# A change to a kernel

A Trainium2 kernel in raw Bass. Each change is traced through the code before it is run; then its result is given, and at the end why.

## The inputs

From the reference program:

~~~python
kernel_name = 'mk_xattn_ffn_d2_seqx_r4_5bd88a'
~~~

The reference program's inputs, by name, type and shape:

~~~text
x: float32 [4, 1024, 256]
ctx_768: float32 [4, 64, 192]
L0_xattn_w_q: float32 [256, 1024]
L0_xattn_w_kv: float32 [192, 2048]
L0_xattn_w_out: float32 [1024, 256]
L0_xattn_b_out: float32 [256]
L0_ffn_w_gate: float32 [768, 256]
L0_ffn_w_up: float32 [768, 256]
L0_ffn_w_down: float32 [256, 768]
L1_xattn_Wq: float32 [256, 1024]
L1_xattn_Wk: float32 [192, 1024]
L1_xattn_Wv: float32 [192, 1024]
L1_xattn_Wo: float32 [1024, 256]
L1_xattn_bo: float32 [256]
L1_xattn_q_down: float32 [256, 32]
L1_xattn_q_up: float32 [32, 1024]
L1_xattn_q_alpha: float32 [1]
L1_xattn_k_down: float32 [192, 32]
L1_xattn_k_up: float32 [32, 1024]
L1_xattn_k_alpha: float32 [1]
L1_xattn_v_down: float32 [192, 32]
L1_xattn_v_up: float32 [32, 1024]
L1_xattn_v_alpha: float32 [1]
L1_xattn_o_down: float32 [1024, 32]
L1_xattn_o_up: float32 [32, 256]
L1_xattn_o_alpha: float32 [1]
L1_xattn_Wk_ipa: float32 [192, 1024]
L1_xattn_Wv_ipa: float32 [192, 1024]
L1_ffn_Wr: float32 [256, 8]
L1_ffn_br: float32 [8]
L1_ffn_W1: float32 [8, 256, 1024]
L1_ffn_b1: float32 [8, 1024]
L1_ffn_W2: float32 [8, 1024, 256]
L1_ffn_b2: float32 [8, 256]
~~~

## The kernel

This version passes the check below. Parts that the changes do not touch are left out, as marked.

~~~python
from contextlib import ExitStack
import concourse.bass as bass
from concourse import mybir
F32 = mybir.dt.float32
I16 = mybir.dt.int16
I32 = mybir.dt.int32
U16 = mybir.dt.uint16
U32 = mybir.dt.uint32
F16 = mybir.dt.float16
ALU = mybir.AluOpType
ACT = mybir.ActivationFunctionType
AX = mybir.AxisListType
RMAX = bass.bass_isa.ReduceOp.max
P = 128
B, S, D = 4, 1024, 256
T = B * S
NT = T // P
# ... lines 18 to 25 left out
FF, QB = 768, 32
# ... lines 27 to 30 left out
HT = HID // P
WN = D * HID // P
TR = 2 * P
CAP = T + TR
ROW = D + 4
# ... lines 36 to 51 left out
    def sb(self, name, shape, dt=F32):
        return self.ctx.enter_context(self.nc.sbuf_tensor(f"{self.tag}_{name}", shape, dt))
    def ps(self, name, shape, dt=F32):
        return self.ctx.enter_context(self.nc.psum_tensor(f"{self.tag}_{name}", shape, dt))
    def sem(self, name):
        sem = self.kept.enter_context(self.nc.semaphore(f"{self.tag}_{name}"))
        self.taken.append(sem)
        return sem
    def block(self):
        return self.ctx.enter_context(self.nc.Block())
def need(eng, sem, n):
    if not (isinstance(n, int) and n <= 0):
        eng.wait_ge(sem, n)
# ... lines 65 to 74 left out
def prepare_first(nc, tag, w, ctx_in, ctxT, ident, M, VW, unscale, x, x_res, stats, x_in, place):
    RING = 6
    OWN, KEYS = 2 + NP // 2, 2 * NP
    with Scope(nc, tag) as s:
# ... lines 79 to 97 left out
        def _(sp):
# ... lines 99 to 104 left out
            for g, sem in enumerate(x_in):
                sp.dma_start(x_res[:, PER * g:PER * g + PER, :],
# ... lines 107 to 109 left out
        def _(pool):
            nc.gpsimd.memset(ident[:, :], 0.0).then_inc(idz, 1)
            pool.wait_ge(idz, 1)
            nc.gpsimd.affine_select(out=ident[:, :], in_=ident[:, :], compare_op=ALU.not_equal, fill=1.0,
# ... lines 114 to 119 left out
        def _(pe):
# ... lines 121 to 131 left out
            for r in range(2):
                b = bank()
                nc.tensor.transpose(ring[:, b, 0:P], crow[:, r, 0:P], ident[:, :])
                nc.tensor.transpose(ring[0:C1, b, P:2 * P], crow[:, r, P:C], ident[:, :]).then_inc(made, 1)
            pe.wait_ge(q_in, 16)
            for g in range(NP // 2):
                b = bank()
                for i in range(2):
                    for t in range(2):
                        last = nc.tensor.transpose(ring[:, b, i * D + t * P:i * D + (t + 1) * P],
                                                   wq[:, t, (2 * g + i) * P:(2 * g + i + 1) * P], ident[:, :])
# ... lines 143 to 188 left out
        def _(dve):
            def statistics(t):
                if t % PER == 0:
                    dve.wait_ge(x_in[t // PER], 16)
                nc.vector.bn_stats(stats[:, t, :], x_res[:, t, :])
# ... lines 194 to 243 left out
def prepare_folded(nc, tag, fold, ident, M, VW, unscale, stats, mv, rstd, nmr):
# ... lines 245 to 247 left out
    with Scope(nc, tag) as s:
# ... lines 249 to 272 left out
        def _(pe):
# ... lines 274 to 281 left out
            for t in range(DT):
                last = nc.tensor.transpose(ring[0:RANK, b, t * P:(t + 1) * P], down[:, t, :], ident[:, :])
            last.then_inc(made, 1)
            for g in range(2):
                b = bank()
                for t in range(4):
                    last = nc.tensor.transpose(ring[0:RANK, b, t * P:(t + 1) * P], odown[:, 4 * g + t, :], ident[:, :])
                last.then_inc(made, 1)
            pe.wait_ge(moved, 1)
            for g in range(GB):
                b = bank()
                for i in range(2):
                    at = slice((2 * g + i) * P, (2 * g + i + 1) * P)
                    for t in range(DT):
                        part = ring[:, b, i * D + t * P:i * D + (t + 1) * P]
                        nc.tensor.matmul(part, wq[:, t, at], ident[:, :], start=True, stop=False)
# ... lines 298 to 322 left out
        def _(dve):
# ... lines 324 to 361 left out
            nc.vector.scalar_tensor_tensor(out=nmr[:, :], in0=mv[:, :, 0], scalar=-1.0, in1=rstd[:, :],
# ... lines 363 to 436 left out
def rstd_of(nc, tag, stats, mv, rstd, nmr=None):
    with Scope(nc, tag) as s:
# ... lines 439 to 442 left out
        def _(dve):
# ... lines 444 to 450 left out
            if nmr is not None:
                dve.wait_ge(c, 1)
                nc.vector.scalar_tensor_tensor(out=nmr[:, :], in0=mv[:, :, 0], scalar=-1.0, in1=rstd[:, :],
# ... lines 454 to 466 left out
def attention(nc, tag, groups, bias_in, x_res, mv, rstd, nmr, stats, ident, M, VW, unscale, experts_w=None, ssq=None, w1=None, totals=None,
# ... lines 468 to 471 left out
    with Scope(nc, tag) as s:
# ... lines 473 to 479 left out
        bias = s.sb("bias", [P, D])
# ... lines 481 to 494 left out
        if quant:
            NB = FF * D // (P * QB)
            qw = quant["w"]
            bam, bsc, brs = (s.sb(n, [P, 3, NB]) for n in ("bam", "bsc", "brs"))
# ... lines 499 to 503 left out
        def tile(buf, t):
            return buf[:, bass.ds(t, 1), :].rearrange("p o d -> p (o d)")
# ... lines 506 to 508 left out
        def _(sp):
            sp.dma_start(bias[:, :], bias_in.unsqueeze(0).to_broadcast([P, D])).then_inc(bias_s, 16)
# ... lines 511 to 514 left out
            def load_half(m, e, h):
# ... lines 516 to 518 left out
                sp.dma_start(half[b][:, :].rearrange("p (t n) -> p t n", n=src.shape[2]),
                             src[bass.ds(e, 1), h * rows:(h + 1) * rows, :].rearrange("o (t p) n -> p (o t) n", p=P)
# ... lines 521 to 540 left out
        def _(pe):
# ... lines 542 to 546 left out
            def turn_x(t, j):
# ... lines 548 to 550 left out
                for d in range(DT):
                    last = nc.tensor.transpose(ps_xT[:, d * P:(d + 1) * P], xn[:, j, d * P:(d + 1) * P], ident[:, :])
                last.then_inc(xT_r, 1)
            def scores(t, j):
# ... lines 555 to 560 left out
                for c in range(2):
                    for n, (d, (a, b)) in enumerate((d, p) for d in range(DT) for p in parts):
                        last = nc.tensor.matmul(ps_s[j][:, c * CH:(c + 1) * CH], a[:, d, :],
                                                b[:, d, bass.ds(off + c * CH, CH)],
                                                start=(n == 0), stop=(n == 3 * DT - 1))
                last.then_inc(sc_r, 1)
            def turn_probs(t, j):
                pe.wait_ge(prob_r, t + 1)
                for g in range(2):
                    need(pe, phi_r, 2 * (t - 1) + g + 1)
                    need(pe, plo_r, 2 * (t - 1) + g + 1)
                    for n in range(4 * g, 4 * g + 4):
                        last = nc.tensor.transpose(ps_p[:, n, :], sc[j][:, 2 * n:2 * n + 2, :], ident[:, :])
                    last.then_inc(pT_r, 1)
            def output(t, j):
# ... lines 576 to 580 left out
                for n in range(NP):
                    for i, (a, b) in enumerate(((pT_hi, v[0]), (pT_hi, v[1]), (pT_lo, v[0]))):
                        last = nc.tensor.matmul(ps_y[:, 0:D], a[j][:, n, :], b[:, bass.ds(off + n * D, D)],
# ... lines 584 to 600 left out
        def _(act):
            def norm(t, j):
                need(act, xT_r, t - 1)
                nc.scalar.activation(xn[:, j, :], tile(x_res, t), ACT.Identity, bias=nmr[:, bass.ds(t, 1)],
                                     scale=rstd[:, bass.ds(t, 1)]).then_inc(xn_r, 1)
# ... lines 606 to 621 left out
            def squares(e, m, h):
# ... lines 623 to 628 left out
                out = part[:, :] if m else w1[0][:, bass.ds(e, 1), h * (WN // 2):(h + 1) * (WN // 2)].rearrange("p a n -> p (a n)")
                nc.scalar.activation(out, part[:, :], ACT.Square, accum_out=ssq[:, bass.ds(2 * m * E + 2 * e + h, 1)]
                                     ).then_inc(ssq_r, 1)
            def high_w(e, h):
                act.wait_ge(scale_r, e + 1)
                nc.scalar.activation(w1[0][:, bass.ds(e, 1), h * (WN // 2):(h + 1) * (WN // 2)].rearrange("p a n -> p (a n)"),
# ... lines 635 to 663 left out
        def _(dve):
# ... lines 665 to 687 left out
            def residual(t):
                dve.wait_ge(y_r, t + 1)
                dve.wait_ge(xb_r, t + 1)
                nc.vector.scalar_tensor_tensor(out=tile(x_res, t), in0=ps_y[:, 0:D], scalar=unscale[:, 1:2],
                                               in1=tile(x_res, t), op0=ALU.mult, op1=ALU.add).then_inc(res_r, 1)
            def statistics(t):
                dve.wait_ge(res_r, t + 1)
                nc.vector.bn_stats(tile(stats, t), tile(x_res, t))
            def scale_of(e):
                dve.wait_ge(ssq_r, 4 * e + 3)
                nc.vector.tensor_tensor(bm[:, :], ssq[:, bass.ds(2 * e, 1)], ssq[:, bass.ds(2 * e + 1, 1)],
                                        ALU.add).then_inc(bm_r, 1)
            def total(e):
# ... lines 701 to 703 left out
                nc.vector.tensor_scalar(totals[:, bass.ds(e, 1)], ps_xT[:, D:D + 1], 1e-30, None, ALU.max).then_inc(chain, 1)
            def scale_a(e):
                dve.wait_ge(whi_r, 2 * e + 1)
                dve.wait_ge(chain, 3 * e + 1)
                nc.vector.tensor_scalar(scale1[:, :].bitcast(I32), totals[:, bass.ds(e, 1)].bitcast(I32), 24, 23,
# ... lines 709 to 715 left out
            def low_w(g, h):
                e = g - 1
                dve.wait_ge(whi_r, 2 * g + h)
                part = [w[:, bass.ds(e, 1), h * (WN // 2):(h + 1) * (WN // 2)].rearrange("p a n -> p (a n)") for w in w1]
                nc.vector.scalar_tensor_tensor(out=part[1], in0=half[h][:, :], scalar=scale1[:, 0:1], in1=part[0],
                                               op0=ALU.mult, op1=ALU.subtract).then_inc(wlo_r, 1)
            def levels(i, part):
                half = slice(part % 2 * NB // 2, (part % 2 + 1) * NB // 2)
                wi, am, sc, rs = qw[i][:, half, :], bam[:, i, half], bsc[:, i, half], brs[:, i, half]
                per = [P, NB // 2, QB]
# ... lines 726 to 793 left out
        def _(pool):
# ... lines 795 to 805 left out
            def add_bias(t):
                pool.wait_ge(xn_r, t + 1)
                nc.gpsimd.tensor_tensor(tile(x_res, t), tile(x_res, t), bias[:, :], ALU.add).then_inc(xb_r, 1)
# ... lines 809 to 822 left out
def quantise_input(nc, x_res, stats, mv, rstd, nmr, scale_x, inv, xT, ident, w, up, WgT, WuT, WdT):
    TC = CH // P
    NM = 9
    with Scope(nc, "qx") as s:
# ... lines 827 to 843 left out
        def _(act):
            def high(m):
                i, (hi, lo) = parts(m)
                act.wait_ge(made, m + 1)
                nc.scalar.activation(hi, banked(m), ACT.Copy, scale=up[:, i:i + 1]).then_inc(high_r, 1)
            def norm(g):
                need(act, t_r, g - 1)
                need(act, am_r, g - 1)
                for i in range(TC):
                    t = TC * g + i
                    last = nc.scalar.activation(xn[g % 2][:, i, :], x_res[:, t, :], ACT.Identity,
                                                bias=nmr[:, t:t + 1], scale=rstd[:, t:t + 1])
                last.then_inc(xn_r, 1)
            high(0)
            high(1)
            act.wait_ge(ve_r, 1)
            nc.scalar.activation(sd[:, :], ve[:, :], ACT.Sqrt).then_inc(sd_r, 1)
            high(2)
            act.wait_ge(nmr_r, 1)
            for g in range(NC):
                norm(g)
                if g + 3 < NM:
                    high(g + 3)
            for m in range(NC + 3, NM):
                high(m)
        @block.tensor
        def _(pe):
            def turn_w(m):
# ... lines 872 to 874 left out
                for a in range(2):
                    for b in range(2):
# ... lines 877 to 880 left out
                        last = nc.tensor.transpose(ring[:, m % 4, (2 * a + b) * P:(2 * a + b + 1) * P], blk, ident[:, :])
                last.then_inc(made, 1)
            def turn_x(g):
                pe.wait_ge(xn_r, g + 1)
                need(pe, e_r, g - 1)
                for d in range(DT):
                    for i in range(TC):
                        last = nc.tensor.transpose(ps[g % 2][:, d, i * P:(i + 1) * P],
                                                   xn[g % 2][:, i, d * P:(d + 1) * P], ident[:, :])
# ... lines 890 to 897 left out
        def _(dve):
# ... lines 899 to 920 left out
            nc.vector.scalar_tensor_tensor(out=nmr[:, :], in0=mv[:, :, 0], scalar=-1.0, in1=rstd[:, :],
# ... lines 922 to 940 left out
def gated_mlp(nc, x_res, stats, scale_x, inv, xT, xq, WgT, WuT, WdT, un, up_dram, gate, fold, l1, ctxT, room, used):
# ... lines 942 to 944 left out
    with Scope(nc, "gm") as s:
# ... lines 946 to 980 left out
        with Scope(nc, "gu") as z:
# ... lines 982 to 993 left out
            def _(pe):
                def half(w, h, c0, mm):
                    for o in range(h * HF, h * HF + HF):
                        n = 0
                        for d in range(DT):
                            for a, b in ((w[0], xq[0]), (w[1], xq[0]), (w[0], xq[1])):
                                last = nc.tensor.matmul(ps[:, o, :], a[:, d, o * P:(o + 1) * P], b[:, d, bass.ds(c0, CH)],
# ... lines 1001 to 1247 left out
                dve.wait_ge(gall, 1)
                nc.vector.tensor_scalar(sc[:, 6:7], sc[:, SU:SU + 1], sc[:, SP:SP + 1], None, ALU.mult).then_inc(c, 1)
                dve.wait_ge(c, 1)
                nc.vector.tensor_scalar(sc[:, 7:8], allr[:, 0:1], sc[:, 6:7], 1.0 / QACT, ALU.mult, ALU.mult).then_inc(c, 1)
                dve.wait_ge(c, 2)
                nc.vector.tensor_scalar(sc[:, 7:8], sc[:, 7:8], 1e-12, None, ALU.max).then_inc(c, 1)
                dve.wait_ge(c, 3)
                nc.vector.reciprocal(sc[:, IG:IG + 1], sc[:, 7:8]).then_inc(c, 1)
                dve.wait_ge(c, 4)
                nc.vector.tensor_scalar(sc[:, IG:IG + 1], sc[:, IG:IG + 1], sc[:, 6:7], None, ALU.mult)
                nc.vector.tensor_scalar(sc[:, 7:8], sc[:, 7:8], un[:, 2:3], None, ALU.mult)
            @block.gpsimd
            def _(pool):
                pool.wait_ge(gred, 1)
                nc.gpsimd.partition_all_reduce(allr[:, 0:1], red[:, 0:1], P, RMAX).then_inc(gall, 1)
        with Scope(nc, "gd") as z:
            lv_r, ohi_r, olo_r, mm, ev = (z.sem(n) for n in ("lv_r", "ohi_r", "olo_r", "mm", "ev"))
            lv = [x[:, :].bitcast(I16) for x in stg]
            hi = [xq[0][:, j, 0:FT * CH] for j in range(2)]
            lo = [xq[1][:, j, 0:FT * CH] for j in range(2)]
            block = z.block()
            TC = CH // P
            @block.gpsimd
            def _(pool):
                pool.wait_ge(lv_r, 4)
                nc.gpsimd.memset(fold["Kd"], 0.0).then_inc(fold["clear"], 1)
            @block.sync
            def _(sp):
                done = 0
                for dst, src, end in fold["in_order"]:
                    if -(-end // (FT * CH)) > done:
                        done = -(-end // (FT * CH))
                        sp.wait_ge(lv_r, done)
                    sp.dma_start(dst, src).then_inc(fold["in"], 16)
            @block.scalar
            def _(act):
                def whole(k):
                    need(act, olo_r, k - 1)
                    nc.scalar.activation(lv[k % 2], gate[:, k * FT * CH:(k + 1) * FT * CH], ACT.Copy,
                                         scale=sc[:, IG:IG + 1]).then_inc(lv_r, 1)
                def high(k):
                    act.wait_ge(lv_r, k + 1)
                    need(act, mm, TC * (k - 1))
                    nc.scalar.copy(hi[k % 2], lv[k % 2]).then_inc(ohi_r, 1)
                whole(0)
                for k in range(NC):
                    if k + 1 < NC:
                        whole(k + 1)
                    high(k)
            @block.vector
            def _(dve):
                def rest(k):
                    dve.wait_ge(ohi_r, k + 1)
                    nc.vector.tensor_tensor(lo[k % 2], lv[k % 2], hi[k % 2], ALU.subtract).then_inc(olo_r, 1)
                def residual(t):
                    dve.wait_ge(mm, t + 1)
                    nc.vector.scalar_tensor_tensor(out=x_res[:, t, :], in0=ps[:, t % TC, 0:D], scalar=sc[:, 7:8],
                                                   in1=x_res[:, t, :], op0=ALU.mult, op1=ALU.add).then_inc(ev, 1)
                def statistics(t):
                    dve.wait_ge(ev, t + 1)
                    nc.vector.bn_stats(stats[:, t, :], x_res[:, t, :])
                rest(0)
                for k in range(NC):
                    if k + 1 < NC:
                        rest(k + 1)
                    for t in range(TC * k, TC * k + TC):
                        residual(t)
                        if t:
                            statistics(t - 1)
                statistics(NT - 1)
            @block.tensor
            def _(pe):
                for k in range(NC):
                    pe.wait_ge(olo_r, k + 1)
                    for i in range(TC):
                        need(pe, ev, TC * (k - 1) + i + 1)
                        for o in range(FT):
                            at = slice(o * CH + i * P, o * CH + (i + 1) * P)
                            for n, (a, b) in enumerate(((hi, WdT[0]), (hi, WdT[1]), (lo, WdT[0]))):
                                last = nc.tensor.matmul(ps[:, i, 0:D], a[k % 2][:, at], b[:, o, :],
# ... lines 1328 to 1340 stand in the diff
        idx = s.sb("idx", [P, TK, 8], U32)
        idf = s.sb("idf", [P, TK, 2])
        oh = s.sb("oh", [P, 2, TK, E])
        ind, tot, incl = s.sb("ind", [P, TK, E]), s.sb("tot", [P, TK, E]), s.sb("incl", [P, TK, E])
        run = s.sb("run", [P, E])
        ones = s.sb("ones", [P, P])
# ... lines 1347 to 1353 stand in the diff
        bm, bmr = s.sb("bm", [P, 2, E]), s.sb("bmr", [P, 2, E])
        wpow = s.sb("wpow", [P, 2, E])
        wsc = s.sb("wsc", [P, 2, E])
        hp, hs = s.sb("hp", [P, E]), s.sb("hs", [P, E])
        pad = s.sb("pad", [P, ROW])
        ntf, nti, jump = s.sb("ntf", [P, E]), s.sb("nti", [P, E], I32), s.sb("jump", [P, E])
        cum = s.sb("cum", [P, E])
        tid = s.sb("tid", [P, NTL])
        ge = s.sb("ge", [P, NTL, E])
        tf = s.sb("tf", [P, 2, NTL])
        cnt = s.sb("cnt", [P, E], I32)
        ps_t = [s.ps(f"ps_t{j}", [P, CH]) for j in range(2)]
        ps_r = [s.ps(f"ps_r{j}", [P, CH]) for j in range(2)]
        ps_c = [s.ps(f"ps_c{j}", [P, CH]) for j in range(2)]
        (cst, xn_r, t_r, xt_r, sc_mm, sc_r, c, e_r, d_r, b1_t, b1_c, ind_r, rank_mm, cnt_r, padded,
# ... lines 1369 to 1375 stand in the diff
        CONSTS = 10
# ... lines 1377 to 1382 stand in the diff
                src = w["L1_ffn_W2"]
                rows = src.shape[1] // 2
                need(sp, wlo_r, q - NS + 1)
                sp.dma_start(stage[q % NS][:, :].rearrange("p (t n) -> p t n", n=src.shape[2]),
                             src[q // 2, (q % 2) * rows:(q % 2 + 1) * rows, :].rearrange("(t p) n -> p t n", p=P)
                             ).then_inc(half_in[q % NS], 16)
            for q in range(NS):
                load_half(q)
            for g in range(B):
                sp.dma_start(acc[g * S:(g + 1) * S, :].rearrange("(p t) d -> p t d", p=P),
                             x_res[:, g * NT // B:(g + 1) * NT // B, :]).then_inc(acc_in, 16)
            for q in range(NS, 2 * E):
                load_half(q)
            sp.wait_ge(cst, CONSTS)
            for q in range(TR // P):
                sp.dma_start(xs[E * CAP + q * P:E * CAP + (q + 1) * P, :], pad[:, :]).then_inc(padded, 16)
            sp.wait_ge(cnt_r, 1)
            for e in range(E):
                n = nc.sync.value_load(cnt[0:1, e:e + 1], min_val=0, max_val=T)
                for q in range(TR // P):
                    sp.dma_start(xs[bass.ds(n + (e * CAP + q * P), P), :], pad[:, :]).then_inc(padded, 16)
            sp.wait_ge(padded, 16 * (E + 1) * (TR // P))
            sp.wait_ge(acc_in, 16 * 4)
        @block.gpsimd
        def _(pool):
            g = nc.gpsimd
            g.iota(eid[:, :], pattern=[[1, E]], base=0, channel_multiplier=0,
                   allow_small_or_imprecise_dtypes=True).then_inc(cst, 1)
            g.iota(base[:, :], pattern=[[CAP, E]], base=0, channel_multiplier=0,
                   allow_small_or_imprecise_dtypes=True).then_inc(cst, 1)
            g.iota(tid[:, :], pattern=[[1, NTL]], base=0, channel_multiplier=0,
                   allow_small_or_imprecise_dtypes=True).then_inc(cst, 1)
            g.iota(tok[:, :].bitcast(I32), pattern=[[S, B], [1, NT // B]], base=0, channel_multiplier=NT // B).then_inc(cst, 1)
            g.memset(ones[:, :], 1.0).then_inc(cst, 1)
            g.memset(pad[:, 0:ROW - 1], 0.0).then_inc(cst, 1)
            g.iota(pad[:, ROW - 1:ROW].bitcast(I32), pattern=[[0, 1]], base=T, channel_multiplier=1).then_inc(cst, 1)
            g.memset(tri[:, :], 1.0).then_inc(cst, 1)
            pool.wait_ge(cst, 8)
            g.affine_select(out=tri[:, :], in_=tri[:, :], compare_op=ALU.is_gt, fill=0.0, base=0,
                            pattern=[[1, P]], channel_multiplier=-1).then_inc(cst, 1)
            g.memset(run[:, :], 0.0).then_inc(cst, 1)
            pool.wait_ge(bm_r, 1)
            g.partition_all_reduce(bmr[:, :, :], bm[:, :, :], P, RMAX).then_inc(bmr_r, 1)
            last_row = g.to_reg(E * CAP - 1)
            for t in range(NT):
# ... lines 1428 to 1438 stand in the diff
            nc.tensor.transpose(ps_c[0][:, 0:E * HT], b1r[:, :], ident[0:E * HT, 0:E * HT]).then_inc(b1_t, 1)
            def turn(t):
                pe.wait_ge(xn_r, t + 1)
# ... lines 1442 to 1448 stand in the diff
                pe.wait_ge(xt_r, t + 1)
                if i == 0:
                    need(pe, sc_r, c - 1)
                for d in range(DT):
                    last = nc.tensor.matmul(ps_r[c % 2][:, i * E:(i + 1) * E], xt[t % 2][:, d, :], wr[:, d, :],
                                            start=(d == 0), stop=(d == DT - 1))
                last.then_inc(sc_mm, 1)
            def rank(c):
                pe.wait_ge(ind_r, c + 1)
                if c == 0:
                    pe.wait_ge(cst, CONSTS)
                    pe.wait_ge(b1_c, 1)
                nc.tensor.matmul(ps_c[0][:, 0:TK * E], tri[:, :], ind[:, :, :], start=True, stop=True).then_inc(rank_mm, 1)
                nc.tensor.matmul(ps_c[1][:, 0:TK * E], ones[:, :], ind[:, :, :], start=True, stop=True).then_inc(rank_mm, 1)
            for t in range(NT):
                turn(t)
                if t:
                    score(t - 1)
                if t % TK == 2 and t > TK:
                    rank(t // TK - 1)
            score(NT - 1)
            rank(NK - 1)
        @block.scalar
# ... lines 1472 to 1479 stand in the diff
                need(act, sc_mm, t - 1)
                nc.scalar.copy(xt[t % 2][:, :, :], ps_t[t % 2][:, 0:D].rearrange("p (d n) -> p d n", d=DT)).then_inc(xt_r, 1)
            def high(q):
                act.wait_ge(half_in[q % NS], 16 * (q // NS + 1))
                nc.scalar.activation(half_of(0, q), stage[q % NS][:, :], ACT.Copy,
                                     scale=wsc[:, 1, q // 2:q // 2 + 1]).then_inc(whi_r, 1)
            def ratio(c):
                act.wait_ge(d_r, c + 1)
                nc.scalar.activation(wt[:, 1, :], wt[:, 0, :], ACT.Exp).then_inc(e_r, 1)
            norm(0)
            for t in range(NT):
                if t + 1 < NT:
                    norm(t + 1)
                copy(t)
                c, i = divmod(t, TK)
# ... lines 1495 to 1501 stand in the diff
        @block.vector
        def _(dve):
            v = nc.vector
            dve.wait_ge(r_in, 48)
            dve.wait_ge(b1_t, 1)
            v.tensor_copy(b1T[:, :], ps_c[0][:, 0:E * HT]).then_inc(b1_c, 1)
            dve.wait_ge(b1_c, 1)
            halves = ssq[:, 2 * E:4 * E].rearrange("p (e h) -> p e h", h=2)
            v.tensor_tensor(bm[:, 0, :], halves[:, :, 0], halves[:, :, 1], ALU.add)
            v.tensor_reduce(bm[:, 1, :], b1T[:, :].rearrange("p (e t) -> p e t", e=E), AX.X, ALU.max,
                            apply_absolute_value=True).then_inc(bm_r, 1)
            n = [0]
            def then(ins):
                n[0] += 1
                ins.then_inc(c, 1)
                dve.wait_ge(c, n[0])
            dve.wait_ge(bmr_r, 1)
            then(v.tensor_scalar(bm[:, 0, :], bmr[:, 0, :], 1e-30, None, ALU.max))
            v.tensor_scalar(wpow[:, 0, :].bitcast(I32), sums[:, :].bitcast(I32), 24, 23,
                            ALU.logical_shift_right, ALU.logical_shift_left)
            then(v.tensor_scalar(wpow[:, 1, :].bitcast(I32), bm[:, 0, :].bitcast(I32), 24, 23,
                                 ALU.logical_shift_right, ALU.logical_shift_left))
            then(v.reciprocal(wsc[:, :, :], wpow[:, :, :]))
            v.tensor_scalar(wsc[:, :, :], wsc[:, :, :], 2.0 ** (14 - 64), None, ALU.mult).then_inc(wsc_r, 1)
            def inner_scales():
                then(v.tensor_scalar(hp[:, :], wpow[:, 0, :], 2.0 ** 65 * D, None, ALU.mult))
                then(v.tensor_tensor(hp[:, :], hp[:, :], bmr[:, 1, :], ALU.add))
                then(v.tensor_scalar(hp[:, :].bitcast(I32), hp[:, :].bitcast(I32), EXPONENT, None, ALU.bitwise_and))
                then(v.reciprocal(hs[:, :], hp[:, :]))
                then(v.tensor_scalar(hs[:, :], hs[:, :], 2.0 ** 14, None, ALU.mult))
                v.tensor_tensor(b1T[:, :].rearrange("p (e t) -> p e t", e=E), b1T[:, :].rearrange("p (e t) -> p e t", e=E),
                                hs[:, :].unsqueeze(2).to_broadcast([P, E, HT]), ALU.mult)
                then(v.tensor_scalar(unscale[:, 0, :], wpow[:, 0, :], 2.0 ** (64 - 14) / XN_SCALE, None, ALU.mult))
                v.tensor_tensor(unscale[:, 0, :], unscale[:, 0, :], hs[:, :], ALU.mult)
                then(v.tensor_scalar(unscale[:, 1, :], wpow[:, 1, :], 2.0 ** (64 - 14), None, ALU.mult))
                then(v.tensor_scalar(hp[:, :], hp[:, :], 2.0 ** -14, None, ALU.mult))
                v.tensor_tensor(unscale[:, 1, :], unscale[:, 1, :], hp[:, :], ALU.mult)
            def low(q):
                dve.wait_ge(whi_r, q + 1)
                v.scalar_tensor_tensor(out=half_of(1, q), in0=stage[q % NS][:, :], scalar=wsc[:, 1, q // 2:q // 2 + 1],
                                       in1=half_of(0, q), op0=ALU.mult, op1=ALU.subtract).then_inc(wlo_r, 1)
            k = [0]
            def link_on(ins):
                k[0] += 1
                ins.then_inc(link, 1)
                dve.wait_ge(link, k[0])
            def choose(c):
                dve.wait_ge(sc_mm, TK * (c + 1))
                v.tensor_tensor(scores[:, :, :], ps_r[c % 2][:, 0:TK * E].rearrange("p (t e) -> p t e", e=E),
                                brb[:, :].unsqueeze(1).to_broadcast([P, TK, E]), ALU.add).then_inc(sc_r, 1)
                dve.wait_ge(sc_r, c + 1)
                for i in range(TK):
                    last = v.max(out=top[:, i, :], in_=scores[:, i, :])
                link_on(last)
                v.tensor_tensor(wt[:, 0, :], top[:, :, 1], top[:, :, 0], ALU.subtract).then_inc(d_r, 1)
                for i in range(TK):
                    last = v.max_index(out=idx[:, i, :], in_max=top[:, i, :], in_values=scores[:, i, :])
                link_on(last)
                link_on(v.tensor_copy(idf[:, :, :], idx[:, :, 0:2]))
                if c == 0:
                    dve.wait_ge(cst, CONSTS)
                for n in range(2):
                    last = v.tensor_tensor(oh[:, n, :, :], idf[:, :, n].unsqueeze(2).to_broadcast([P, TK, E]),
                                           eid[:, :].unsqueeze(1).to_broadcast([P, TK, E]), ALU.is_equal)
# ... lines 1566 to 1574 stand in the diff
                link_on(v.tensor_tensor(out[:, :, D + 2], wt[:, 1, :], wt[:, 2, :], ALU.mult))
                v.tensor_tensor(out[:, :, D + 1], wt[:, 2, :], out[:, :, D + 2], ALU.subtract)
                v.tensor_copy(out[:, :, D], idf[:, :, 0])
                v.tensor_copy(out[:, :, D + 3].bitcast(U32), tok[:, TK * c:TK * c + TK])
                dve.wait_ge(rank_mm, 2 * (c + 1))
                link_on(v.tensor_copy(tot[:, :, :], ps_c[1][:, 0:TK * E].rearrange("p (t e) -> p t e", e=E)))
                for e in range(E):
                    last = v.tensor_tensor_scan(incl[:, :, e], ones[:, 0:TK], tot[:, :, e], run[:, e:e + 1],
                                                ALU.mult, ALU.add)
                link_on(last)
                v.tensor_copy(run[:, :], incl[:, TK - 1, :])
                link_on(v.tensor_tensor(tot[:, :, :], incl[:, :, :], tot[:, :, :], ALU.subtract))
                link_on(v.tensor_tensor(tot[:, :, :], ps_c[0][:, 0:TK * E].rearrange("p (t e) -> p t e", e=E), tot[:, :, :],
                                        ALU.add))
                link_on(v.tensor_tensor(tot[:, :, :], tot[:, :, :], base[:, :].unsqueeze(1).to_broadcast([P, TK, E]), ALU.add))
                for n in range(2):
                    last = v.tensor_tensor(oh[:, n, :, :], oh[:, n, :, :], tot[:, :, :], ALU.mult)
                link_on(last)
# ... lines 1593 to 1599 stand in the diff
            for m in range(NK):
                choose(m)
                place(m)
# ... lines 1603 to 1609 stand in the diff
            then(v.tensor_scalar(nti[:, :], nti[:, :], 8, None, ALU.logical_shift_right))
            then(v.tensor_copy(ntf[:, :], nti[:, :]))
            then(v.tensor_tensor_scan(cum[:, :], ones[:, 0:E], ntf[:, :], 0.0, ALU.mult, ALU.add))
            v.tensor_scalar(jump[:, :], ntf[:, :], -1.0, float(CAP // TR), ALU.mult, ALU.add)
            then(v.tensor_tensor(ge[:, :, :], tid[:, :].unsqueeze(2).to_broadcast([P, NTL, E]),
                                 cum[:, :].unsqueeze(1).to_broadcast([P, NTL, E]), ALU.is_ge))
            then(v.tensor_reduce(tf[:, 1, :], ge[:, :, :], AX.X, ALU.add))
            then(v.tensor_tensor(ge[:, :, :], ge[:, :, :], jump[:, :].unsqueeze(1).to_broadcast([P, NTL, E]), ALU.mult))
            then(v.tensor_reduce(tf[:, 0, :], ge[:, :, :], AX.X, ALU.add))
# ... lines 1619 to 1625 stand in the diff
        row = [s.sb(f"row{j}", [P, Q, ROW]) for j in range(2)]
        meta = [s.sb(f"meta{j}", [P, Q, 4]) for j in range(2)]
        first = s.sb("first", [P, Q, 1])
        mt = [s.sb(f"mt{j}", [P, Q, 2]) for j in range(2)]
        xT_hi, xT_lo = ([s.sb(f"xT_{n}{j}", [P, DT, TR], F16) for j in range(2)] for n in ("hi", "lo"))
        hT = s.sb("hT", [P, HT, TR])
        hT_hi, hT_lo = ([s.sb(f"hT_{n}{j}", [P, HT, TR], F16) for j in range(2)] for n in ("hi", "lo"))
        yb = s.sb("yb", [P, Q, D])
        yo = [s.sb(f"yo{j}", [P, Q, D]) for j in range(2)]
        b2s = x_res[:, 0:E, :]
        ps_t = s.ps("ps_t", [P, DT, TR])
        ps_h = s.ps("ps_h", [P, HT, TR])
        ps_y = [s.ps(f"ps_y{j}", [P, Q, D]) for j in range(2)]
        b2_in, t_r, xhi_r, xlo_r, h_mm, hf_r, hhi_r, hlo_r, y_mm, meta_r, mt_r, yb_r, yo_r, added = (
            s.sem(n) for n in ("b2_in", "t_r", "xhi_r", "xlo_r", "h_mm", "hf_r", "hhi_r", "hlo_r",
                               "y_mm", "meta_r", "mt_r", "yb_r", "yo_r", "added"))
        row_in = [s.sem(f"row_in{j}") for j in range(2)]
        begun, turned, first_r = s.sem("begun"), s.sem("turned"), s.sem("first_r")
        block = s.block()
        def look_up(eng, what, i, top):
            return eng.value_load(table[0:1, what, bass.ds(i, 1)], min_val=0, max_val=top)
        def in_pairs(eng, lead, lag, step):
            odd = NTL % 2
            for k in range(-lead, 4 + odd):
                step(k, k % 2)
            with eng.Fori(2, NTL // 2 - 2, 1) as i:
                for j in range(2):
                    step(2 * i + (j + odd), (j + odd) % 2)
            for k in range(NTL - 4, NTL + lag):
                step(k, k % 2)
        @block.sync
        def _(sp):
            def load(i, j):
                r = look_up(nc.sync, 0, i, E * CAP // TR)
                need(sp, t_r, i - 1)
                need(sp, meta_r, i - 1)
                sp.dma_start(row[j][:, :, :], xs[bass.ds(r * TR, TR), :].rearrange("(q p) d -> p q d", p=P)
                             ).then_inc(row_in[j], 16)
            def step(k, j):
                if there(k + 3, NTL):
                    load(k + 3, (j + 1) % 2)
            load(0, 0)
            sp.dma_start(b2s, b2.unsqueeze(0).to_broadcast([P, E, D])).then_inc(b2_in, 16)
            in_pairs(nc.sync, 2, 0, step)
        @block.tensor
        def _(pe):
            def turn_x(i, j):
                pe.wait_ge(row_in[j], 16 * (i // 2 + 1))
                need(pe, xlo_r, i)
                for d in range(DT):
                    for q in range(Q):
                        last = nc.tensor.transpose(ps_t[:, d, q * P:(q + 1) * P], row[j][:, q, d * P:(d + 1) * P], ident[:, :])
                last.then_inc(t_r, 1)
            def up(i, j):
                e = look_up(nc.tensor, 1, i, E - 1)
                pe.wait_ge(xhi_r, i + 1)
                pe.wait_ge(xlo_r, i + 1)
                whi, wlo = (x[:, :, :].rearrange("p e n -> p (e n)") for x in w1)
                for g in range(2):
                    need(pe, hf_r, 2 * (i - 1) + g + 1)
                    for n in range(4 * g, 4 * g + 4):
                        m = 0
                        for d in range(DT):
                            for a, b in ((whi, xT_hi[j]), (whi, xT_lo[j]), (wlo, xT_hi[j])):
                                last = nc.tensor.matmul(ps_h[:, n, :], a[:, bass.ds(e * WN + d * HID + n * P, P)], b[:, d, :],
                                                        start=(m == 0), stop=(m == 3 * DT - 1))
                                m += 1
                    last.then_inc(h_mm, 1)
            def down(i, j):
                e = look_up(nc.tensor, 1, i, E - 1)
                pe.wait_ge(hlo_r, 2 * i + 2)
                need(pe, yb_r, i - 1)
                whi, wlo = (x[:, :, :].rearrange("p e n -> p (e n)") for x in w2)
                for q in range(Q):
                    for n in range(HT):
                        for m, (a, b) in enumerate(((hT_hi[j], whi), (hT_hi[j], wlo), (hT_lo[j], whi))):
                            last = nc.tensor.matmul(ps_y[j][:, q, :], a[:, n, q * P:(q + 1) * P],
                                                    b[:, bass.ds(e * WN + n * D, D)],
                                                    start=(n == 0 and m == 0), stop=(n == HT - 1 and m == 2))
                last.then_inc(y_mm, 1)
# ... lines 1706 to 1714 left out
        def _(act):
# ... lines 1716 to 1719 left out
            def relu(i, j):
                e = look_up(nc.scalar, 1, i, E - 1)
                for g in range(2):
# ... lines 1723 to 1725 left out
                    for n in range(4 * g, 4 * g + 4):
                        last = nc.scalar.activation(hT[:, n, :], ps_h[:, n, :], ACT.Relu,
                                                    bias=b1T[:, bass.ds(e * HT + n, 1)], scale=unscale[:, 0, bass.ds(e, 1)])
# ... lines 1729 to 1736 left out
        def _(dve):
            def take_meta(i, j):
                dve.wait_ge(row_in[j], 16 * (i // 2 + 1))
                need(dve, mt_r, i - 1)
                nc.vector.tensor_copy(meta[j][:, :, :], row[j][:, :, D:ROW]).then_inc(meta_r, 1)
            def keep_meta(i, j):
                e = look_up(nc.vector, 1, i, E - 1)
                need(dve, added, 16 * Q * (i - 1))
                dve.wait_ge(meta_r, i + 1)
                need(dve, mt_r, i)
                nc.vector.scalar_tensor_tensor(out=first[:, :, :], in0=meta[j][:, :, 0:1], scalar=eid[:, bass.ds(e, 1)],
# ... lines 1748 to 1764 left out
            def weigh(i, j):
# ... lines 1766 to 1770 left out
                nc.vector.scalar_tensor_tensor(out=yb[:, :, :], in0=ps_y[j][:, :, :], scalar=unscale[:, 1, bass.ds(e, 1)],
                                               in1=b2s[:, bass.ds(e, 1), :].to_broadcast([P, Q, D]),
# ... lines 1773 to 1789 left out
        def _(pool):
            last_row = nc.gpsimd.to_reg(T - 1)
            def add(i, j):
                pool.wait_ge(yo_r, i + 1)
                for q in range(Q):
                    need(pool, added, 16 * (Q * i + q))
                    pool.sem_inc(begun, 1)
                    nc.gpsimd.indirect_dma_start(out=acc[:, :],
                                                 out_offset=bass.IndirectOffsetOnAxis(ap=mt[j][:, q, 1:2].bitcast(U32), axis=0),
                                                 in_=yo[j][:, q, :], in_offset=None, bounds_check=last_row, oob_is_err=False,
# ... lines 1800 to 1802 left out
def program(nc, w, out):
    with ExitStack() as always, ExitStack() as first, ExitStack() as second, Scope(nc, "main") as s:
        Scope.kept = always
        x_res = s.sb("x_res", [P, NT, D])
        mv, rstd = s.sb("mv", [P, NT, 2]), s.sb("rstd", [P, NT])
        nmr = s.sb("nmr", [P, NT])
        stats = s.sb("stats", [P, NT, 6])
        ident = s.sb("ident", [P, P])
# ... lines 1811 to 1819 left out
        def cross(layer, weights, groups, bias, M, arena=None, quant=None, fold=None, w1=None, sums=None, used=(), ahead=None):
            with Scope(nc, f"c{layer}") as z:
                VW = [z.sb(f"VW{i}", [P, B, NP, D], F16) for i in range(2)]
                unscale = z.sb("unscale", [P, 2])
                if layer == 0:
                    prepare_first(nc, "pa0", weights, w["ctx_768"], ctxT, ident, M, VW, unscale, w["x"], x_res, stats, x_in,
                                  arena[:, 3 * FF * D // P:3 * FF * D // P + 10 * INNER])
                    rstd_of(nc, "r0", stats, mv, rstd, nmr)
                else:
                    prepare_folded(nc, "pa1", fold, ident, M, VW, unscale, stats, mv, rstd, nmr)
                attention(nc, f"at{layer}", groups, bias, x_res, mv, rstd, nmr, stats, ident, M, VW, unscale,
                          (w["L1_ffn_W1"], w["L1_ffn_W2"]) if layer else None, ssq, w1, sums, quant, used, ahead)
        with Scope(nc, "a") as a:
# ... lines 1833 to 1849 left out
            with Scope(nc, "f") as z:
# ... lines 1851 to 1857 left out
                quantise_input(nc, x_res, stats, mv, rstd, nmr, scale_x, inv, xT, ident, wq8, up, WgT, WuT, WdT)
                up_dram = nc.dram_tensor("up_scratch", (2 * NC, P, FT // 2 * CH), F32, kind="Internal").ap()
                gated_mlp(nc, x_res, stats, scale_x, inv, xT, xq, WgT, WuT, WdT, un, up_dram, gate, fold, l1, ctxT, room, used)
# ... lines 1861 to 1864 left out
            with Scope(nc, "e") as z:
# ... lines 1866 to 1878 left out
                xs = nc.dram_tensor("xs", (E * CAP + TR, ROW), F32, kind="Internal").ap()
                acc = out.rearrange("b s d -> (b s) d")
                rstd_of(nc, "r4", stats, mv, rstd, nmr)
                route(nc, w, router, b1T, eid, x_res, rstd, nmr, ident, w2, ssq, sums, unscale, xs, acc, table)
                experts(nc, w["L1_ffn_b2"], b1T, eid, x_res, w1, w2, unscale, ident, xs, acc, table)
# ... lines 1884 to 1897 left out
~~~

## The check

Each version is built for the chip and then run in the instruction-level simulator with its race detector on. The run must end, and the outputs must be finite and agree with the reference within bounds. A version can fail by a data race, a semaphore race, a deadlock, NaN or inf, wrong values, a read of memory that it has not written, or a refusal by the build. The simulator fills memory that was never written with NaN and refuses most reads of bytes that still belong to an earlier tile.

## Change 1, to the kernel above

~~~diff
--- before.py
+++ after.py
@@ -1328,13 +1328,14 @@
                                                         start=(o == 0 and n == 0), stop=(o == FT - 1 and n == 2))
                         last.then_inc(mm, 1)
 def route(nc, w, router, b1T, eid, x_res, rstd, nmr, ident, w2, ssq, sums, unscale, xs, acc, table):
-    TK = 8
+    TK = 4
+    NB = 4
     NK = NT // TK
     NS = 4
-    HIGHS = ((), (1, 3, 5, 7), (0, 1, 3, 4, 6, 7), (0, 1, 3, 4, 6, 7))
+    HIGHS = ((),) + 5 * ((1, 3),) + 2 * ((0, 1, 3),)
     with Scope(nc, "rt") as s:
         wr, brb, b1r, r_in = (router[n] for n in ("wr", "brb", "b1r", "in"))
-        pay = [s.sb(f"pay{j}", [P, TK, ROW]) for j in range(2)]
+        pay = [s.sb(f"pay{j}", [P, TK, ROW]) for j in range(NB)]
         xt = [s.sb(f"xt{j}", [P, DT, P]) for j in range(2)]
         scores = s.sb("scores", [P, TK, E])
         top = s.sb("top", [P, TK, 8])
@@ -1347,7 +1348,7 @@
         tri = s.sb("tri", [P, P])
         wt = s.sb("wt", [P, 3, TK])
         posf = s.sb("posf", [P, TK, 2])
-        pos = [s.sb(f"pos{j}", [P, TK, 2], U32) for j in range(2)]
+        pos = [s.sb(f"pos{j}", [P, TK, 2], U32) for j in range(NB)]
         tok = s.sb("tok", [P, NT], U32)
         base = s.sb("base", [P, E])
         stage = [s.sb(f"stage{j}", [P, WN // 2]) for j in range(NS)]
@@ -1369,7 +1370,7 @@
          meta_r, acc_in) = (s.sem(n) for n in (
             "cst", "xn_r", "t_r", "xt_r", "sc_mm", "sc_r", "c", "e_r", "d_r", "b1_t", "b1_c", "ind_r",
             "rank_mm", "cnt_r", "padded", "meta_r", "acc_in"))
-        sent = [s.sem(f"sent{j}") for j in range(2 * TK)]
+        sent = [s.sem(f"sent{j}") for j in range(NB * TK)]
         half_in = [s.sem(f"half_in{j}") for j in range(NS)]
         wsc_r, whi_r, wlo_r, bm_r, bmr_r, link = (
             s.sem(n) for n in ("wsc_r", "whi_r", "wlo_r", "bm_r", "bmr_r", "link"))
@@ -1377,6 +1378,8 @@
         block = s.block()
         def half_of(part, q):
             return w2[part][:, q // 2, (q % 2) * (WN // 2):(q % 2 + 1) * (WN // 2)]
+        def highs_to(c):
+            return sum(len(h) for h in HIGHS[:c])
         @block.sync
         def _(sp):
             def load_half(q):
@@ -1428,11 +1431,11 @@
                 c, i = divmod(t, TK)
                 pool.wait_ge(meta_r, c + 1)
                 for k in range(2):
-                    g.indirect_dma_start(out=xs[:, :], out_offset=bass.IndirectOffsetOnAxis(ap=pos[c % 2][:, i, k:k + 1], axis=0),
-                                         in_=pay[c % 2][:, i, :], in_offset=None, bounds_check=last_row,
-                                         oob_is_err=True).then_inc(sent[t % (2 * TK)], 16)
-            for j in range(2 * TK):
-                pool.wait_ge(sent[j], 32 * NT // (2 * TK))
+                    g.indirect_dma_start(out=xs[:, :], out_offset=bass.IndirectOffsetOnAxis(ap=pos[c % NB][:, i, k:k + 1], axis=0),
+                                         in_=pay[c % NB][:, i, :], in_offset=None, bounds_check=last_row,
+                                         oob_is_err=True).then_inc(sent[t % (NB * TK)], 16)
+            for j in range(NB * TK):
+                pool.wait_ge(sent[j], 32 * len(range(j, NT, NB * TK)))
         @block.tensor
         def _(pe):
             pe.wait_ge(r_in, 48)
@@ -1442,7 +1445,7 @@
                 need(pe, xt_r, t - 1)
                 for d in range(DT):
                     last = nc.tensor.transpose(ps_t[t % 2][:, d * P:(d + 1) * P],
-                                               pay[t // TK % 2][:, t % TK, d * P:(d + 1) * P], ident[:, :])
+                                               pay[t // TK % NB][:, t % TK, d * P:(d + 1) * P], ident[:, :])
                 last.then_inc(t_r, 1)
             def score(t):
                 c, i = divmod(t, TK)
@@ -1472,8 +1475,8 @@
         def _(act):
             def norm(t):
                 c, i = divmod(t, TK)
-                need(act, sent[t % (2 * TK)], 32 * (c // 2))
-                nc.scalar.activation(pay[c % 2][:, i, 0:D], x_res[:, t, :], ACT.Identity, bias=nmr[:, t:t + 1],
+                need(act, sent[t % (NB * TK)], 32 * (c // NB))
+                nc.scalar.activation(pay[c % NB][:, i, 0:D], x_res[:, t, :], ACT.Identity, bias=nmr[:, t:t + 1],
                                      scale=rstd[:, t:t + 1]).then_inc(xn_r, 1)
             def copy(t):
                 act.wait_ge(t_r, t + 1)
@@ -1495,7 +1498,7 @@
                 if t == TK:
                     act.wait_ge(wsc_r, 1)
                 if i in HIGHS[c]:
-                    high(sum(len(h) for h in HIGHS[:c]) + HIGHS[c].index(i))
+                    high(highs_to(c) + HIGHS[c].index(i))
                 if t % TK == 1 and t > TK:
                     ratio(t // TK - 1)
             ratio(NK - 1)
@@ -1566,9 +1569,9 @@
                 link_on(last)
                 v.tensor_tensor(ind[:, :, :], oh[:, 0, :, :], oh[:, 1, :, :], ALU.add).then_inc(ind_r, 1)
             def place(c):
-                out = pay[c % 2]
+                out = pay[c % NB]
                 for i in range(TK):
-                    need(dve, sent[c % 2 * TK + i], 32 * (c // 2))
+                    need(dve, sent[c % NB * TK + i], 32 * (c // NB))
                 dve.wait_ge(e_r, c + 1)
                 link_on(v.tensor_scalar(wt[:, 0, :], wt[:, 1, :], 1.0, None, ALU.add))
                 link_on(v.reciprocal(wt[:, 2, :], wt[:, 0, :]))
@@ -1593,7 +1596,7 @@
                 for n in range(2):
                     last = v.tensor_reduce(posf[:, :, n], oh[:, n, :, :], AX.X, ALU.add)
                 link_on(last)
-                v.tensor_copy(pos[c % 2][:, :, :], posf[:, :, :]).then_inc(meta_r, 1)
+                v.tensor_copy(pos[c % NB][:, :, :], posf[:, :, :]).then_inc(meta_r, 1)
             def lows(a, b):
                 for q in range(a, b):
                     low(q)
@@ -1603,7 +1606,7 @@
                 if m == 0:
                     inner_scales()
                 if m < NK - 1:
-                    lows(4 * m, 4 * m + 4)
+                    lows(highs_to(m), highs_to(m + 1))
             then(v.tensor_copy(cnt[:, :], run[:, :]))
             dve.sem_inc(cnt_r, 1)
             then(v.tensor_scalar(nti[:, :], run[:, :], float(TR - 1), None, ALU.add))
@@ -1619,7 +1622,7 @@
             then(v.tensor_tensor(tf[:, 0, :], tf[:, 0, :], tid[:, :], ALU.add))
             v.tensor_scalar(table[:, 0, :], tf[:, 0, :], float(E * CAP // TR), None, ALU.min)
             v.tensor_scalar(table[:, 1, :], tf[:, 1, :], float(E - 1), None, ALU.min)
-            lows(12, 16)
+            lows(highs_to(NK - 1), highs_to(NK))
 def experts(nc, b2, b1T, eid, x_res, w1, w2, unscale, ident, xs, acc, table):
     Q = TR // P
     with Scope(nc, "ex") as s:
~~~

### Trace

1. The hunks, in order.
- Constants: `TK` 8→4, so `NK` = 32/4 = 8. `NB = 4`. `HIGHS` becomes eight tuples. `pay` has 4 slots of 4 rows.
- `pos`: 4 slots of [P,4,2].
- `sent`: `NB * TK` = 16 semaphores.
- New helper `highs_to(c)`.
- Pool: scatter sources and index operands use `c % NB`, semaphores use `t % 16`, and the closing wait counts are written as `32 * len(range(j, NT, NB * TK))`.
- PE `turn`: source `pay[t // TK % NB]`.
- ACT `norm`: slot and `sent` wait. The `high` index goes through `highs_to`.
- DVE `place`: slot, `sent` waits and `pos` slot.
- DVE `lows` ranges, inside the loop and at the tail.

2. Space and build. `pay` was 2×8 rows and is now 4×4 rows, the same bytes. `pos` is likewise unchanged, and all [P,TK,...] buffers shrink. `sent` was 16 and stays 16. PSUM use `TK*E` halves. `NB` is assigned in `route` before use, and `highs_to` is defined before the engine bodies that call it. No operand changes dtype or memory. `v.max` still gives 8 values per row of `scores`, whose width E is unchanged. E follows from the old tail `lows(12, 16)` and `range(NS, 2 * E)`: 16 halves, so E = 8.

3. Does `HIGHS` issue each half once? The lengths are 0,2,2,2,2,2,3,3, total 16. `highs_to` gives 0,0,2,4,6,8,10,13,16 for c = 0..8. Halves by chunk: chunk 1 has 0,1; chunk 2 has 2,3; chunk 3 has 4,5; chunk 4 has 6,7; chunk 5 has 8,9; chunk 6 has 10,11,12; chunk 7 has 13,14,15. DVE `lows` uses the same cuts, with the tail `lows(13, 16)`. All 16 are covered in order.

4. Can `pay` be reused too early? Norm of t=16 has c=4, so it waits `sent[0]` ≥ 32*(4//4) = 32. Token 0's two scatters give 32, and the next user of `sent[0]` is token 16, which follows its own norm. `place(4)` waits `sent[4%4*4+i]` = `sent[0..3]` ≥ 32. For c=7, t=28, the wait is on `sent[12]` ≥ 32, raised by token 12. The last Pool wait is `len(range(j, 32, 16))` = 2, so 64: four scatters of 16. The counts match, and each `sent` value has fixed contributors. `turn(t)` reads the slot after `xn_r` ≥ t+1. `pos[c%4]` is rewritten in `place(c)` after those same `sent` waits.

5. Does the PSUM for ranks and scores hold with shorter chunks? `rank(c)` waits `ind_r` ≥ c+1, raised at the end of `choose(c)`, which DVE issues after `place(c-1)` has read `ps_c`; its `link_on` waits complete those reads. `score` of chunk c with i=0 waits `sc_r` ≥ c-1, meaning `choose(c-2)` has read that `ps_r` slot. Both close.

6. Does ACT start `high` with scales ready? At `t == TK` = 4 it waits `wsc_r`; the first high is at t=5 (`i=1` in chunk 1). DVE raises `wsc_r` before `choose(0)`. Nothing there depends on t ≥ 4.

7. Now the staging ring, which has NS = 4 slots. The chain is `need(sp, wlo_r, q - NS + 1)` before load q; `act.wait_ge(half_in[q % NS], 16 * (q // NS + 1))` before high q; `dve.wait_ge(whi_r, q + 1)` before low q. So high q needs low q-4 complete. DVE runs `choose(m)`, `place(m)`, then `lows(highs_to(m), highs_to(m + 1))`. `place(m)` has `dve.wait_ge(e_r, c + 1)`, raised by `ratio(m)`. ACT issues `ratio(t // TK - 1)` when `t % TK == 1`, after the `if i in HIGHS[c]: high(...)` of the same t. Hence ratio(m) is at t = 4(m+1)+1, behind the high at i=1.

8. First trips. At t=5, high(0): load 0 needs nothing. Then ratio(0) lets `place(0)` finish, and `lows(0,0)` is empty. At t=9, high(2) is a free load, then ratio(1), `place(1)`, lows 0 and 1. At t=13, high(4) needs low(0), in block m=1, whose ratio(1) was at t=9. It closes.

9. Middle trips. At t=17, high(6) needs low(2) in block m=2, with ratio(2) at t=13. At t=21, high(8) needs low(4) in m=3, with ratio(3) at t=17. At t=24, high(10) needs low(6) in m=4, with ratio(4) at t=21. At t=25, high(11) needs low(7), also m=4. At t=27, high(12) needs low(8) in m=5, with ratio(5) at t=25, already issued. PE's `rank(5)` at its t=26 needs `ind_r` ≥ 6 from `choose(5)`, and from ACT nothing later than norm(26) and copy(25), both issued by ACT at t=25. These pass.

10. Last chunk. At t=28, i=0, high(13) needs low(9), in block m=5 (8,9): fine. At t=29, i=1: `HIGHS[7]` = (0,1,3), index of 1 is 1, so this is high(14). It waits `half_in[2]` ≥ 16*(14//4+1) = 64, the fourth load into slot 2 (q = 2, 6, 10, 14). SP's load 14 waits `wlo_r` ≥ 14-4+1 = 11, which takes lows 0..10. low(10) belongs to block m=6, since `highs_to(6)` = 10.

11. Can block m=6 be reached? DVE must finish `place(6)` first, which waits `e_r` ≥ 7. The seventh `e_r` increment is ratio(6). It is issued at ACT t = 29 (29 % 4 = 1, 29//4-1 = 6), after high(14) in ACT's program. So ACT waits on SP's load 14, SP waits on low(10), DVE waits on ratio(6), and ratio(6) stands behind ACT's wait. `wlo_r` stops at 10 and `e_r` at 6. Is there another source for either? `wlo_r` is raised only in `low`, `e_r` only in `ratio`, and the DVE tail lows come later still. The cycle is closed.

12. Check that the old schedule avoided this, to test the reading. Old chunk 3 at t=25 issued high(11), needing low(7), in old block m=1 (`lows(4, 8)`), with ratio(1) at t=17. Old chunk 2 at t=17 issued high(5), needing low(1) in block m=0. The old cuts of four per block ran ahead of the highs, so no cycle arose. The new cuts tie block m to chunk m's own highs and three halves per late chunk use up the ring's slack.

13. Weighing. Buffer reuse, semaphore counts and coverage of the halves close. The cycle at t=29 depends on program order and counts only, so it occurs on every schedule, before any output is complete. No earlier race or bad read was found. The forecast is a deadlock in `route` among ACT, SP and DVE.

Verdict before the run: it deadlocks (chance of passing: 3 in 100).

### Result

The version deadlocked.

~~~text
DeadlockException: Deadlock detected!
simulate(): machine quiescent with 20 timeline(s) still parked — deadlock:
  core 0 I-8031: parked on SemWait { wait: SyncWait { sync_type: semaphore, id: 213, ant_name: Some("rt_wlo_r"), wait_mode: sem_ge_imm, wait_value: Some(11), wait_reg: None }, receive_overhead_ns: 0 }
  core 0 I-8312: parked on SemWait { wait: SyncWait { sync_type: semaphore, id: 128, ant_name: Some("rt_meta_r"), wait_mode: sem_ge_imm, wait_value: Some(7), wait_reg: None }, receive_overhead_ns: 8 }
  core 0 I-8597: parked on SemWait { wait: SyncWait { sync_type: semaphore, id: 142, ant_name: Some("rt_xn_r"), wait_mode: sem_ge_imm, wait_value: Some(32), wait_reg: None }, receive_overhead_ns: 12 }
  core 0 I-8787: parked on SemWait { wait: SyncWait { sync_type: semaphore, id: 217, ant_name: Some("rt_half_in2"), wait_mode: sem_ge_imm, wait_value: Some(64), wait_reg: None }, receive_overhead_ns: 8 }
  core 0 I-9228: parked on SemWait { wait: SyncWait { sync_type: semaphore, id: 136, ant_name: Some("rt_e_r"), wait_mode: sem_ge_imm, wait_value: Some(7), wait_reg: None }, receive_overhead_ns: 7 }
[cut]
~~~

## Trying a fix

Step 11 found this cycle: SP parks on rt_wlo_r 11, ACT on rt_half_in2 64, DVE on rt_e_r 7. The new `HIGHS` with matching `lows` cuts set it off. A repair must let ratio(6) issue before high(14); reordering ACT keeps the new schedule.

~~~diff
--- before.py
+++ after.py
@@ -1498,8 +1498,8 @@
                 if t == TK:
                     act.wait_ge(wsc_r, 1)
+                if t % TK == 1 and t > TK:
+                    ratio(t // TK - 1)
                 if i in HIGHS[c]:
                     high(highs_to(c) + HIGHS[c].index(i))
-                if t % TK == 1 and t > TK:
-                    ratio(t // TK - 1)
             ratio(NK - 1)
         @block.vector
~~~

At t=29 ratio(6) needs only `choose(6)`, whose scores and preceding lows 8 and 9 depend on work already issued. Norm(30) and copy(29) also precede, so PE reaches rank(6), `place(6)` finishes and low(10) frees load 14. High(15) then needs low(11) in the same block. Counts and buffer space stay unchanged. The risk is a race or deadlock elsewhere that the first one hid; the retraced `pay`, `wt` and PSUM reuse shows none. Chance of passing: 90 in 100.

The patched version passed the check.

The run confirms that ACT's order closed the cycle; the patched version was not run on a chip. The patch cures the fault and keeps the re-cut. It gives up starting the high at `i=1` before `ratio`'s wait on `d_r`. "A repair must let ratio(6) issue before high(14)" is too strong: by the code, putting `low(10)` into block 5, after `high(10)` at t=24, also frees load 14; no run tested that.

## Why change 1 failed

An engine must not wait for a ring slot whose release depends on work that it issues later. This comes from the code's program order and counts. The old cuts of four lows per block kept the releases ahead of the highs, so the same ACT order was harmless. The Trainium skill's PSUM page says that the ScalarE and VectorE queues are strict FIFO, so the same waits would hang a chip (not run).

The trace in hindsight. The forecast was right. Steps 10 and 11 decided it, and both hold. Recounted, the cuts 0,0,2,4,6,8,10,13,16 hold, and the earlier highs do close, the last being `high(13)` on `low(9)`. E = 8 in step 2 was inferred from the old tail and the load range, since its definition is left out; the printed wait value 64 fits. The patched version keeps the buffer slots and `sent` counts of step 4, so its pass supports their closure in the simulator.

To carry over. When a change re-cuts how work is interleaved over a fixed ring of staging slots, take each load's slot-free wait to the block that raises it, and check that no engine waits for that load before issuing what the block itself needs, down to the last chunk.
